# A change to a kernel

A Trainium2 kernel in Tile for eight cores. Each change is traced through the code before it is run; then its result is given, and at the end why.

## The inputs

From the reference program:

~~~python
kernel_name = 'mk_macaron_d1_jaxref_r8_a60bdd'
~~~

The reference program's inputs, by name, type and shape, before any split over the cores:

~~~text
L0_attn_x: bfloat16 [1, 2048, 128]
L0_attn_wq: bfloat16 [128, 128]
L0_attn_w_down: bfloat16 [128, 64]
L0_attn_wk_up: bfloat16 [64, 128]
L0_attn_wv_up: bfloat16 [64, 128]
L0_attn_wo: bfloat16 [128, 128]
L0_ffn_in_proj_w: bfloat16 [384, 128]
L0_ffn_in_proj_b: bfloat16 [384]
L0_ffn_out_proj_w: bfloat16 [128, 128]
L0_ffn_out_proj_b: bfloat16 [128]
L0_ffn_ln1_g: bfloat16 [128]
L0_ffn_ln1_b: bfloat16 [128]
L0_ffn_ln2_g: bfloat16 [128]
L0_ffn_ln2_b: bfloat16 [128]
L0_ffn_wg: bfloat16 [128, 8]
L0_ffn_w1: bfloat16 [8, 128, 512]
L0_ffn_b1: bfloat16 [8, 512]
L0_ffn_w2: bfloat16 [8, 512, 128]
L0_ffn_b2: bfloat16 [8, 128]
~~~

## The kernel

This version passes the check below.

~~~python
import numpy as np
import ml_dtypes
import concourse.bass as bass
from concourse import mybir
from contextlib import ExitStack
BF = mybir.dt.bfloat16
F32 = mybir.dt.float32
U32 = mybir.dt.uint32
ALU = mybir.AluOpType
AF = mybir.ActivationFunctionType
ALL = [list(range(8))]
CORES = ("core_a", "core_b", "hbm")
SCALE = float(1.0 / np.sqrt(np.float32(8.0)))
def input_shard_spec():
    return {
        "L0_ffn_w1": (CORES, None, None),
        "L0_ffn_w2": (CORES, None, None),
        "L0_ffn_b1": (CORES, None),
        "L0_ffn_b2": (CORES, None),
    }
def _shared_table():
    p = np.arange(128)
    ident = np.eye(128)
    center = np.eye(128) - 1.0 / 128
    both = []
    for j in (p % 4, p // 2 % 4):
        both.append(((j[:, None] == j[None]) & (p[:, None] < p[None])).astype(float))
        both.append((j[:, None] == np.arange(4)[None]).astype(float))
    perm = np.zeros((128, 128))
    perm[p, p // 8 * 8 + p % 4 * 2 + p // 4 % 2] = 1
    head = (p[:, None] // 8 % 8 == np.arange(8)[None]).astype(float)
    iota = np.tile(np.arange(8.0), (128, 1))
    return np.concatenate([ident, center, both[0], both[2], perm, both[1], both[3], head, iota], 1).astype(np.float32)
def _core_table():
    p = np.arange(128)
    inv = 1.0 / 10000.0 ** (np.arange(0, 8, 2, dtype=np.float32) / 8)
    freq = inv[(p % 8) // 2]
    out = np.zeros((8, 128, 896), np.float32)
    for c in range(8):
        for a in range(2):
            tok = ((4 * a + p % 4) * 256 + 32 * c + p // 4).astype(np.float32)
            ang = (tok[None] * freq[:, None]).astype(np.float32)
            out[c, :, a * 256 : a * 256 + 128] = np.cos(ang)
            out[c, :, a * 256 + 128 : a * 256 + 256] = np.sin(ang)
        out[c, 0, 512:640] = np.where(p // 16 > c, -30000.0, 0.0)
        out[c, 64, 512:640] = out[c, 0, 512:640]
        for f, jj in enumerate((p % 4, p // 2 % 4)):
            for r in range(8):
                for j in range(4):
                    out[c, r * 4 + j, 640 + 128 * f : 768 + 128 * f] = (j < jj) | ((j == jj) & (r < c))
    return out
def kernel(tc, ins, outs):
    nc = tc.nc
    I = {k.replace("L0_ffn_", "").replace("L0_attn_", "a_"): v for k, v in ins.items()}
    out = outs[0]
    bf = ml_dtypes.bfloat16
    shared_d = nc.inline_tensor(_shared_table().astype(bf), name="shared_tab")
    core_d = nc.inline_tensor(_core_table().astype(bf), name="core_tab")
    E = mybir.EngineType
    with ExitStack() as es:
        es.enter_context(tc.manual_schedule(engines={E.PE, E.Activation, E.DVE, E.Pool}))
        wp = es.enter_context(tc.sbuf_pool(name="wp", bufs=1))
        sp = es.enter_context(tc.sbuf_pool(name="sp", bufs=2))
        pp = es.enter_context(tc.sbuf_pool(name="pp", bufs=10))
        early = es.enter_context(ExitStack())
        psP = early.enter_context(tc.psum_pool(name="psP", bufs=7))
        psW = early.enter_context(tc.psum_pool(name="psW", bufs=1))
        psS = psA = psM = None
        def W(shape, dt=BF, name=None):
            return wp.tile(shape, dt, name=name)
        def M(dt=F32, wide=True):
            n = 512 if dt == F32 else 1024
            if psS is None:
                return psP.tile([128, n], dt, name="p", tag="p")
            if wide:
                return psS.tile([128, 2 * n], dt, name="S", tag="S")
            return psM.tile([128, n], dt, name="m", tag="m")
        sh = W([128, 664], BF, "sh")
        nc.scalar.dma_start(out=sh[:], in_=shared_d[:, :])
        ident, center, perm = sh[:, 0:128], sh[:, 128:256], sh[:, 512:640]
        before = sh[:, 256:384], sh[:, 384:512]
        page = sh[:, 640:644], sh[:, 644:648]
        head, iota = sh[:, 648:656], sh[:, 656:664]
        wv_s, ow_s = W([128, 128], BF, "wv_s"), W([128, 128], BF, "ow_s")
        nc.scalar.dma_start(out=ow_s[:], in_=I["out_proj_w"][:, :])
        nc.scalar.dma_start(out=wv_s[:], in_=I["in_proj_w"][256:384, :])
        w1_s, w2_s = W([128, 512], BF, "w1_s"), W([128, 4, 128], BF, "w2_s")
        nc.scalar.preload_act_table_set("natural_log_exp_and_others")
        pid = nc.sync.partition_id()
        xv = I["a_x"][0].rearrange("(a j r i) d -> r a i j d", a=2, r=8, i=32)
        x_in = []
        for a in range(2):
            t = W([128, 128], BF, f"x{a}")
            nc.sync.dma_start(out=t[:], in_=xv[bass.ds(pid, 1), a])
            x_in.append(t)
            if a == 0:
                nc.sync.dma_start(out=w1_s[:], in_=I["w1"][0])
                nc.sync.dma_start(out=w2_s[:], in_=I["w2"][0].rearrange("(f p) k -> p f k", p=128))
        ct = W([128, 896], BF, "ct")
        nc.sync.dma_start(out=ct[:], in_=core_d[bass.ds(pid, 1)].rearrange("o p f -> (o p) f"))
        maskK, prior = ct[:, 512:640], (ct[:, 640:768], ct[:, 768:896])
        rowsO, rowsG, rowsB = (W([128, 128], BF, "rows" + n) for n in "OGB")
        for t in (rowsO, rowsG, rowsB):
            nc.vector.memset(t[:], 0.0)
        nc.gpsimd.dma_start(out=rowsO[0:1, :], in_=I["in_proj_b"][256:384].unsqueeze(0))
        nc.gpsimd.dma_start(out=rowsO[1:2, :], in_=I["out_proj_b"][:].unsqueeze(0))
        nc.gpsimd.dma_start(out=rowsG[0:1, :], in_=I["ln1_g"][:].unsqueeze(0))
        nc.gpsimd.dma_start(out=rowsG[1:2, :], in_=I["ln1_b"][:].unsqueeze(0))
        nc.gpsimd.dma_start(out=rowsB[0:4, :], in_=I["b1"][0].rearrange("(f p) -> f p", p=128))
        nc.gpsimd.dma_start(out=rowsB[4:5, :], in_=I["b2"][:, :])
        nc.gpsimd.dma_start(out=rowsB[5:6, :], in_=I["ln2_g"][:].unsqueeze(0))
        nc.gpsimd.dma_start(out=rowsB[6:7, :], in_=I["ln2_b"][:].unsqueeze(0))
        eps = W([128, 1], F32, "eps")
        nc.vector.memset(eps[:], 1e-5)
        mhalf = W([128, 1], F32, "mhalf")
        nc.vector.memset(mhalf[:], -0.5)
        warm_s = W([128, 512], BF, "warm_s")
        nc.vector.memset(warm_s[:], 0.0)
        ones = W([128, 128], BF, "ones")
        nc.vector.memset(ones[:], 1.0)
        onesH = W([128, 4, 32], BF, "onesH")
        nc.vector.memset(onesH[:], 0.0)
        for hh in range(4):
            nc.vector.memset(onesH[:, hh, 8 * hh : 8 * hh + 8], 1.0)
        wg_s = W([128, 8], BF, "wg_s")
        nc.sync.dma_start(out=wg_s[:], in_=I["wg"][:, :])
        wq_s, wd_s = W([128, 128], BF, "wq_s"), W([128, 64], BF, "wd_s")
        wkv_s, wo_s = W([64, 2, 128], BF, "wkv_s"), W([128, 128], BF, "wo_s")
        nc.sync.dma_start(out=wd_s[:], in_=I["a_w_down"][:, :])
        nc.sync.dma_start(out=wkv_s[:, 0, :], in_=I["a_wk_up"][:, :])
        nc.sync.dma_start(out=wkv_s[:, 1, :], in_=I["a_wv_up"][:, :])
        nc.sync.dma_start(out=wq_s[:], in_=I["a_wq"][:, :])
        nc.sync.dma_start(out=wo_s[:], in_=I["a_wo"][:, :])
        W12all = W([128, 8, 128], BF, "W12all")
        b12all = W([128, 128], BF, "b12all")
        Call = [[W([128, 8], BF, f"C{f}{a}") for a in range(2)] for f in range(2)]
        Kall = [W([128, 8, 128], BF, f"K{a}") for a in range(2)]
        Vall = [W([128, 8, 128], BF, f"V{a}") for a in range(2)]
        Fall = [W([64, 8, 2, 128], BF, f"F{a}") for a in range(3)]
        nc.gpsimd.memset(b12all[:].bitcast(F32), 0.0)
        for f in range(2):
            for a in range(2):
                nc.vector.memset(Call[f][a][:], 0.0)
        ohT = [[W([128, 128], BF, f"ohT{f}{a}") for a in range(2)] for f in range(2)]
        for f in range(2):
            for a in range(2):
                nc.gpsimd.memset(ohT[f][a][:].bitcast(F32), 0.0)
        shared_outs = [W12all, b12all, *Call[0], *Call[1], *Kall, *Vall, *Fall]
        cc = es.enter_context(
            tc.collective(replica_groups=ALL, shared_outs=[t[:] for t in shared_outs], sems=13)
        )
        sem_of = {id(t): cc.sems[n] for n, t in enumerate(shared_outs)}
        def gather(dst, src, pattern, to=None, **kw):
            s = sem_of[id(dst)]
            inc = 0
            for t, f in zip(to or [dst[:]], src if isinstance(src, list) else [src]):
                inc += cc.remote_dma_broadcast_einops(t, f, remote_sem=s, repeat=pattern, **kw)
            cc.wait_inc(s, inc, acquire=[dst[:]])
        Qf = [W([128, 2, 4, 128], BF, f"Qf{a}") for a in range(2)]
        Vp = [W([128, 8, 4, 4, 32], BF, f"Vp{a}") for a in range(2)]
        for n in range(3):
            nc.vector.memset(Vp[0][:, 2 * n : 2 * n + 2], 0.0)
        nc.gpsimd.memset(Vp[1][:].rearrange("p x g h c -> p (x g h c)").bitcast(F32), 0.0)
        ident32 = W([128, 128], F32, "ident32")
        nc.vector.tensor_copy(ident32[:], ident)
        center32 = W([128, 128], F32, "center32")
        nc.vector.tensor_copy(center32[:], center)
        perm32 = W([128, 128], F32, "perm32")
        nc.gpsimd.tensor_copy(perm32[:], perm)
        head32 = W([128, 8], F32, "head32")
        nc.gpsimd.tensor_copy(head32[:], head)
        iota32 = W([128, 8], U32, "iota32")
        nc.vector.tensor_copy(iota32[:], iota)
        owT = W([128, 128], BF, "owT")
        M1 = W([128, 128], F32, "M1")
        cols = W([128, 2], F32, "cols")
        biasbc = W([128, 128], F32, "biasbc")
        g1c, b1c = cols[:, 0:1], cols[:, 1:2]
        def row(rows, n):
            return ident[:, n : n + 1].to_broadcast([128, 128]), rows[:]
        wg32 = W([128, 8], F32, "wg32")
        w12, b12 = W([128, 128], BF, "w12"), W([1, 128], BF, "b12")
        rep = W([128, 4, 128], F32, "rep")
        g1b, b1b, g2h, b2h = (rep[:, n, :] for n in range(4))
        wqk = W([128, 4, 128], BF, "wqk")
        wvv = W([128, 128], BF, "wvv")
        def fold():
            owT_p = M(BF)
            nc.tensor.transpose(owT_p[:, 0:128], ow_s[:], ident)
            nc.vector.tensor_copy(owT[:], owT_p[:, 0:128])
            wf_p = M()
            nc.tensor.matmul(wf_p[:, 0:128], wv_s[:], owT[:], start=True, stop=True)
            G = W([128, 128], F32, "G")
            nc.vector.tensor_tensor(G[:], wf_p[:, 0:128], ident32[:], op=ALU.add)
            nc.vector.memset(Vp[0][:, 6:8], 0.0)
            yield
            M1_p = M()
            nc.tensor.matmul(M1_p[:, 0:128], center32[:], G[:], start=True, stop=True)
            nc.vector.tensor_copy(M1[:], M1_p[:, 0:128])
            yield
            rowsO_p = M(BF)
            nc.tensor.transpose(rowsO_p[:, 0:128], rowsO[:], ident)
            bvb = W([128, 1], BF, "bvb")
            nc.scalar.copy(bvb[:], rowsO_p[:, 0:1])
            bias_p = M()
            nc.tensor.matmul(bias_p[:, 0:128], bvb[:].to_broadcast([128, 128]), owT[:], start=True, stop=False)
            nc.tensor.matmul(bias_p[:, 0:128], *row(rowsO, 1), start=False, stop=True)
            nc.scalar.copy(biasbc[:], bias_p[:, 0:128])
            yield
        def expert():
            w1T_p = M(BF)
            for f in range(4):
                nc.tensor.transpose(w1T_p[:, f * 128 : f * 128 + 128], w1_s[:, f * 128 : f * 128 + 128], ident)
            w1T = W([128, 512], BF, "w1T")
            nc.scalar.copy(w1T[:], w1T_p[:, 0:512])
            yield
            w12_p = M()
            for f in range(4):
                nc.tensor.matmul(w12_p[:, 0:128], w1T[:, f * 128 : f * 128 + 128], w2_s[:, f, :], start=f == 0, stop=f == 3)
            nc.scalar.copy(w12[:], w12_p[:, 0:128])
            gather(W12all, w12[:], "R p f -> S p R f")
            yield
            rowsG_p = M(BF)
            nc.tensor.transpose(rowsG_p[:, 0:128], rowsG[:], ident)
            nc.scalar.copy(cols[:], rowsG_p[:, 0:2])
            nc.scalar.copy(wg32[:], wg_s[:])
            yield
        def biases():
            colB_p = M(BF)
            nc.tensor.transpose(colB_p[:, 0:128], rowsB[:], ident)
            colsb = W([128, 4], BF, "colsb")
            nc.scalar.copy(colsb[:], colB_p[:, 0:4])
            yield
            rep_p = M()
            for n, src in enumerate((row(rowsG, 0), row(rowsG, 1), row(rowsB, 5), row(rowsB, 6))):
                nc.tensor.matmul(rep_p[:, n * 128 : n * 128 + 128], *src, start=True, stop=True)
            yield
            b12_p = M()
            for f in range(4):
                nc.tensor.matmul(b12_p[0:1, 0:128], colsb[:, f : f + 1], w2_s[:, f, :], start=f == 0, stop=False)
            nc.tensor.matmul(b12_p[0:1, 0:128], ident[:, 4:5], rowsB[:], start=False, stop=True)
            yield
            nc.scalar.copy(b12[:], b12_p[0:1, 0:128])
            gather(b12all, b12[:], "R p f -> S (R p) f", to=[b12all[0:8]])
            yield
            nc.scalar.copy(rep[:, 0:2, :].rearrange("p a b -> p (a b)"), rep_p[:, 0:256])
            nc.scalar.mul(rep[:, 2:4, :].rearrange("p a b -> p (a b)"), rep_p[:, 256:512], 0.5)
            yield
        def kweights():
            wdT_p = M(BF)
            nc.tensor.transpose(wdT_p[0:64, 0:128], wd_s[:], ident)
            wdT = W([64, 128], BF, "wdT")
            nc.scalar.copy(wdT[:], wdT_p[0:64, 0:128])
            yield
            wkv_p = M()
            nc.tensor.matmul(wkv_p[:, 0:256], wdT[:], wkv_s[:].rearrange("p a b -> p (a b)"), start=True, stop=True)
            nc.scalar.copy(wvv[:], wkv_p[:, 128:256])
            nc.scalar.copy(wqk[:, 0, :], wkv_p[:, 0:128])
            nc.scalar.copy(wqk[:, 2, :], wq_s[:])
            yield
            for w in (0, 2):
                pair = lambda n: wqk[:, n, :].rearrange("p (m two) -> p m two", two=2)
                nc.scalar.mul(pair(w + 1)[:, :, 0], pair(w)[:, :, 1], -1.0)
                nc.scalar.copy(pair(w + 1)[:, :, 1], pair(w)[:, :, 0])
            yield
        def moments(src, nm):
            s6 = sp.tile([128, 6], F32, name="s6")
            nc.vector.bn_stats(s6[:], src)
            mv = sp.tile([128, 2], F32, name="mv" + nm)
            nc.vector.bn_aggr(mv[:], s6[:])
            return mv
        def rsqrt(mv, nm, pool):
            r = sp.tile([128, 1], F32, name="r" + nm)
            if pool:
                nc.gpsimd.tensor_tensor(r[:], mv[:, 1:2], eps[:], op=ALU.add)
                nc.gpsimd.tensor_tensor(r[:], r[:], mhalf[:], op=ALU.pow)
            else:
                nc.scalar.activation(r[:], mv[:, 1:2], AF.Ln, bias=eps[:])
                nc.scalar.activation(r[:], r[:], AF.Exp, scale=-0.5)
            return r[:]
        def ffn(f, a, xin, dst, shadow, pool):
            def m(dt=F32):
                return M(dt, wide=not shadow)
            def rstd(mv, nm, bit):
                return rsqrt(mv, nm, pool & bit)
            def copy(o, i):
                if shadow and f:
                    nc.vector.tensor_copy(o, i)
                else:
                    nc.scalar.copy(o, i)
            if f == 0:
                xT_p = m(BF)
                nc.tensor.transpose(xT_p[:, 0:128], xin, ident)
                xT = sp.tile([128, 128], F32, name="xT")
                nc.scalar.copy(xT[:], xT_p[:, 0:128])
                yield 0
                mv0 = moments(xin, "0")
                yield
                r0 = rstd(mv0, "0", 1)
                yield
                z = m()
                nc.tensor.matmul(z[:, 0:128], xT[:], M1[:], start=True, stop=True)
            else:
                On = xin
                at_p, z = m(), None
                nc.tensor.matmul(at_p[:, 0:128], perm32[:], x1[a][:], start=True, stop=False)
                if not shadow:
                    z = m()
                    nc.tensor.matmul(z[:, 0:128], x1T[a][:], M1[:], start=True, stop=False)
                yield
                On = On()
                nc.tensor.matmul(at_p[:, 0:128], On, wo32[:], start=False, stop=True)
                if not shadow:
                    nc.tensor.matmul(z[:, 0:128], On, woM1[:], start=False, stop=True)
                yield
                mv0 = moments(at_p[:, 0:128], "0")
                xin = x2[a][:]
                copy(xin, at_p[:, 0:128])
                if shadow:
                    yield
                    z = m()
                    nc.tensor.matmul(z[:, 0:128], x1T[a][:], M1[:], start=True, stop=False)
                    nc.tensor.matmul(z[:, 0:128], On, woM1[:], start=False, stop=True)
                r0 = rstd(mv0, "0", 1)
            yield
            u = sp.tile([128, 128], F32, name="u")
            nc.vector.scalar_tensor_tensor(u[:], z[:, 0:128], r0, biasbc[:], op0=ALU.mult, op1=ALU.add)
            yield 0
            mv1 = moments(u[:], "1")
            m1 = mv1[:, 0:1]
            yield
            r1 = rstd(mv1, "1", 1)
            yield
            n1 = sp.tile([128, 128], F32, name="n1")
            nc.vector.tensor_scalar(n1[:], u[:], m1, r1, op0=ALU.subtract, op1=ALU.mult)
            yield
            nT_p = m()
            nc.tensor.transpose(nT_p[:, 0:128], n1[:], ident32[:])
            yield
            yT = sp.tile([128, 128], F32, name="yT")
            nc.vector.tensor_scalar(yT[:], nT_p[:, 0:128], g1c, b1c, op0=ALU.mult, op1=ALU.add)
            yield
            lg = m()
            nc.tensor.matmul(lg[:, 0:8], yT[:], wg32[:], start=True, stop=True)
            yield 0
            yTb = sp.tile([128, 128], BF, name="yTb")
            (nc.vector.tensor_copy if shadow else nc.scalar.copy)(yTb[:], yT[:])
            yield
            wideP = not shadow
            def experts(h, P):
                nc.tensor.matmul(P, yTb[:], W12all[:, 4 * h : 4 * h + 4, :].rearrange("p e k -> p (e k)"), start=True, stop=True)
            if wideP:
                P = []
                for h in range(2):
                    if h:
                        yield 0
                    P.append(m()[:, 0:512])
                    experts(h, P[h])
                P = [t.rearrange("p (e k) -> p e k", e=4) for t in P]
                yield
            mx = sp.tile([128, 8], F32, name="mx")
            nc.vector.max(mx[:], lg[:, 0:8])
            yield 0
            ix = sp.tile([128, 8], U32, name="ix")
            nc.vector.max_index(ix[:], mx[:], lg[:, 0:8])
            yield 0
            oh = sp.tile([128, 8], BF, name="oh")
            nc.vector.tensor_tensor(oh[:], iota32[:], ix[:, 0:1].to_broadcast([128, 8]), op=ALU.is_equal)
            nmx = sp.tile([128, 1], F32, name="nmx")
            nc.vector.tensor_scalar(nmx[:], mx[:, 0:1], -1.0, None, op0=ALU.mult)
            lgs = lg[:, 0:8]
            if shadow:
                lgs = sp.tile([128, 8], F32, name="lgs")
                nc.vector.tensor_copy(lgs[:], lg[:, 0:8])
                lgs = lgs[:]
            if not shadow:
                oh32 = sp.tile([128, 8], F32, name="oh32")
                nc.vector.tensor_tensor(oh32[:], iota32[:], ix[:, 0:1].to_broadcast([128, 8]), op=ALU.is_equal)
            yield
            cnt = M(wide=False)
            nc.tensor.matmul(cnt[0:4, 0:8], page[f], oh[:], start=True, stop=True)
            cs = sp.tile([4, 8], BF, name="cs")
            nc.vector.tensor_copy(cs[:], cnt[0:4, 0:8])
            gather(Call[f][a], cs[:], "R p f -> S (R p) f", to=[Call[f][a][0:32]])
            yield 0
            ohT_p = cnt[:, 128:256]
            nc.tensor.matmul(ohT_p[0:8, 0:128], oh[:], ident, start=True, stop=True)
            yield
            pm = [sp.tile([128, 4, 128], BF, name=f"pm{h}") for h in range(2)]
            def chosen(h, P):
                nc.vector.tensor_tensor(
                    pm[h][:], P, oh[:, 4 * h : 4 * h + 4].unsqueeze(2).to_broadcast([128, 4, 128]), op=ALU.mult
                )
            if not shadow:
                for e in range(4):
                    nc.scalar.mul(pm[1][:, e, :], P[1][:, e, :], oh32[:, 4 + e : 5 + e])
                yield 0
                chosen(0, P[0][:, 0:4, :])
                yield
            ex = sp.tile([128, 8], F32, name="ex")
            es_ = sp.tile([128, 1], F32, name="es_")
            nc.scalar.activation(ex[:], lgs, AF.Exp, bias=nmx[:], accum_out=es_[:])
            yield 0
            nc.vector.tensor_copy(ohT[f][a][0:8, :], ohT_p[0:8, 0:128])
            yield 0
            y1 = sp.tile([128, 128], F32, name="y1")
            nc.gpsimd.tensor_tensor(y1[:], n1[:], g1b, op=ALU.mult)
            nc.gpsimd.tensor_tensor(y1[:], y1[:], b1b, op=ALU.add)
            xb = sp.tile([128, 128], F32, name="xb")
            nc.gpsimd.tensor_tensor(xb[:], xin, b2h, op=ALU.add)
            gate = sp.tile([128, 1], F32, name="gate")
            nc.vector.reciprocal(gate[:], es_[:])
            og = sp.tile([128, 8], F32, name="og")
            nc.vector.tensor_tensor(og[:], oh[:], gate[:].to_broadcast([128, 8]), op=ALU.mult)
            yield
            if shadow:
                for h in range(2):
                    P = m()
                    experts(h, P[:, 0:512])
                    yield
                    chosen(h, P[:, 0:512].rearrange("p (e k) -> p e k", e=4))
                    yield
            osel_p = m()
            for e in range(8):
                nc.tensor.matmul(osel_p[:, 0:128], ident, pm[e // 4][:, e % 4, :], start=e == 0, stop=False)
            nc.tensor.matmul(osel_p[:, 0:128], ohT[f][a][:], b12all[:], start=False, stop=True)
            if shadow:
                yield
                osel = sp.tile([128, 128], F32, name="osel")
                nc.vector.tensor_copy(osel[:], osel_p[:, 0:128])
                osel = osel[:]
            else:
                osel = osel_p[:, 0:128]
            yield
            loc = M(wide=False)
            nc.tensor.matmul(loc[:, 0:8], before[f], oh[:], start=True, stop=False)
            if a == 1:
                nc.tensor.matmul(loc[:, 0:8], ones[:], Call[f][0][:], start=False, stop=False)
            nc.tensor.matmul(loc[:, 0:8], prior[f], Call[f][a][:], start=False, stop=True)
            yield
            kj = sp.tile([128, 8], F32, name="kj")
            gk = sp.tile([128, 1], F32, name="gk")
            nc.vector.scalar_tensor_tensor(kj[:], loc[:, 0:8], 256.0, og[:], op0=ALU.is_lt, op1=ALU.mult, accum_out=gk[:])
            yield 0
            u2 = sp.tile([128, 128], F32, name="u2")
            nc.vector.scalar_tensor_tensor(u2[:], osel, gk[:], y1[:], op0=ALU.mult, op1=ALU.add)
            yield 0
            mv2 = moments(u2[:], "2")
            m2 = mv2[:, 0:1]
            yield
            r2 = rstd(mv2, "2", 2)
            yield 0
            t = sp.tile([128, 128], F32, name="t")
            nc.vector.scalar_tensor_tensor(t[:], u2[:], m2, g2h, op0=ALU.subtract, op1=ALU.mult)
            yield
            nc.vector.scalar_tensor_tensor(dst, t[:], r2, xb[:], op0=ALU.mult, op1=ALU.add)
            yield
        x1 = [W([128, 128], F32, f"x1{a}") for a in range(2)]
        x2 = [W([128, 128], F32, f"x2{a}") for a in range(2)]
        x1T = [W([128, 128], F32, f"x1T{a}") for a in range(2)]
        wo32, woM1 = W([128, 128], F32, "wo32"), W([128, 128], F32, "woM1")
        y3 = [W([128, 128], BF, f"y3{a}") for a in range(2)]
        def qkv(a, shadow):
            def m(dt=F32):
                return M(dt, wide=not shadow)
            mv3 = moments(x1[a][:], "3")
            m3 = mv3[:, 0:1]
            yield
            r3 = rsqrt(mv3, "3", shadow)
            yield
            xn = sp.tile([128, 128], BF, name="xn")
            nc.vector.tensor_scalar(xn[:], x1[a][:], m3, r3, op0=ALU.subtract, op1=ALU.mult)
            yield
            xT_p = m(BF)
            nc.tensor.transpose(xT_p[:, 0:128], xn[:], ident)
            yield
            xnT = sp.tile([128, 128], BF, name="xnT")
            nc.vector.tensor_copy(xnT[:], xT_p[:, 0:128])
            yield
            k_p, q_p = m(), None if shadow else m()
            if shadow:
                q_p = k_p[:, 256:512]
            for w in range(4):
                dst = k_p[:, w * 128 : w * 128 + 128] if w < 2 else q_p[:, w * 128 - 256 : w * 128 - 128]
                nc.tensor.matmul(dst, wqk[:, w, :], xnT[:], start=True, stop=True)
            v_p = None
            if not shadow:
                v_p = m()
                nc.tensor.matmul(v_p[:, 0:128], xnT[:], wvv[:], start=True, stop=True)
            yield
            cs_ = ct[:, a * 256 : a * 256 + 256]
            abk = sp.tile([128, 256], F32, name="abk")
            nc.vector.tensor_tensor(abk[:], k_p[:, 0:256], cs_, op=ALU.mult)
            kx = sp.tile([128, 128], BF, name="kx")
            nc.vector.tensor_tensor(kx[:], abk[:, 0:128], abk[:, 128:256], op=ALU.add)
            gather(Kall[a], kx[:], "R p t -> S p R t")
            yield 0
            abq = sp.tile([128, 256], F32, name="abq")
            nc.vector.tensor_tensor(abq[:], q_p[:, 0:256], cs_, op=ALU.mult)
            qx = sp.tile([128, 4, 32], BF, name="qx")
            perm = lambda ap: ap.rearrange("p (i j) -> p j i", j=4)
            nc.vector.tensor_tensor(qx[:], perm(abq[:, 0:128]), perm(abq[:, 128:256]), op=ALU.add)
            yield
            if shadow:
                v_p = m()
                nc.tensor.matmul(v_p[:, 0:128], xnT[:], wvv[:], start=True, stop=True)
                yield
            v = sp.tile([128, 128], BF, name="v")
            if shadow:
                nc.vector.tensor_copy(v[:], v_p[:, 0:128])
            else:
                nc.scalar.copy(v[:], v_p[:, 0:128])
            gather(Vall[a], v[:], "R (i jh) f -> S (R i) jh f", sizes={"jh": 8, "i": 16})
            for gl in range(2):
                yield 0
                if gl and a == 0:
                    for hh in range(4):
                        nc.scalar.mul(Qf[a][:, 1, hh, :], qx[:].rearrange("p j i -> p (j i)"), head32[:, 4 + hh : 5 + hh])
                    continue
                nc.vector.tensor_tensor(
                    Qf[a][:, gl, :, :],
                    qx[:].rearrange("p j i -> p (j i)").unsqueeze(1).to_broadcast([128, 4, 128]),
                    head[:, 4 * gl : 4 * gl + 4].unsqueeze(2).to_broadcast([128, 4, 128]),
                    op=ALU.mult,
                )
            yield
            flat = Vp[a][:].rearrange("p x g h c -> p (x g) (h c)")
            vsrc = Vall[a][:].rearrange("p x (g c) -> p (x g) c", g=4)
            for hh in range(4):
                nc.vector.tensor_copy(flat[:, :, 40 * hh : 40 * hh + 8], vsrc[:, :, 8 * hh : 8 * hh + 8])
            yield
        def plan(a):
            blocks = [(b, j, h) for b in range(a + 1) for j in range(4) for h in range(2)]
            units, two = [], []
            for blk in blocks:
                b, j, h = blk
                nj = 4 - j if b == a else 4
                if nj >= 3:
                    units.append(([(blk, 0), (blk, 2)], nj * 128, 1, []))
                    units.append(([(blk, 1), (blk, 3)], nj * 128, 1, [blk]))
                    if len(units) == 4:
                        units[1], units[2] = units[2], units[1]
                elif nj == 2:
                    units.append(([(blk, g) for g in (0, 1, 2, 3)], 256, 2, [blk]))
                else:
                    two.append(blk)
                    if len(two) == 2:
                        units.append(([(bk, g) for g in range(4) for bk in two], 128, 4, list(two)))
            return blocks, units
        def attend(tiles, fill, ended, boost):
            work = []
            for a in tiles:
                blocks, units = plan(a)
                work += [(a, n, blocks, u) for n, u in enumerate(units)]
            where, accs = {}, {}
            def qk(a, n, unit):
                pieces, cols, per, _ = unit
                S = psS.tile([128, 2, 512], F32, name="S", tag="S")
                half = len(pieces) // 2
                if boost(a, n):
                    nc.tensor.matmul(S[:, 0, :], ones[:], warm_s[:], start=True, stop=True)
                for step in range(2):
                    for q0 in range(half):
                        for q in (q0, q0 + half):
                            blk, g = pieces[q]
                            b, j, h = blk
                            diag = b == a
                            if step and not diag:
                                continue
                            rows = slice(0, 64) if g < 2 else slice(64, 128)
                            dst = S[:, q // per, (q % per) * cols : (q % per) * cols + cols]
                            if step == 0:
                                nc.tensor.matmul(
                                    dst,
                                    Kall[b][rows].rearrange("p r (i x) -> p (r i) x", x=8)[:, :, 4 * h + j],
                                    Qf[a][rows, g % 2, :, 32 * (j if diag else 0) : 128],
                                    start=q % per == 0,
                                    stop=not diag,
                                    skip_group_check=True,
                                )
                            else:
                                nc.tensor.matmul(
                                    dst.rearrange("p (h c) -> p h c", h=4)[:, :, 0:32],
                                    maskK[rows],
                                    ones[rows].rearrange("p (h c) -> p h c", h=4),
                                    start=False,
                                    stop=True,
                                    skip_group_check=True,
                                )
                P = pp.tile([128, 2, 512], BF, name="P")
                nc.scalar.activation(P[:, :, 0 : per * cols], S[:, :, 0 : per * cols], AF.Exp, scale=SCALE)
                for q, (blk, g) in enumerate(pieces):
                    where[(a, blk, g)] = P[:, q // per, (q % per) * cols : (q % per) * cols + cols]
            def pv(a, blk, blocks):
                b, j, h = blk
                first = a not in accs
                if first:
                    accs[a] = psA.tile([128, 4, 128], F32, name="acc", tag="acc")
                j0 = j if b == a else 0
                for which in (1, 0):
                    for hh in range(4):
                        for g in range(4):
                            src = where[(a, blk, g)].rearrange("p (h c) -> p h c", h=4)[:, hh, :]
                            lhsT = Vp[b][:, 4 * h + j, g, hh, :] if which == 0 else onesH[:, hh, :]
                            nc.tensor.matmul(
                                accs[a][32 * g : 32 * g + 32, which, 32 * j0 : 128],
                                lhsT,
                                src,
                                start=first and which == 1 and hh == 0,
                                stop=blk == blocks[-1] and which == 0 and hh == 3,
                                skip_group_check=True,
                            )
                if blk == blocks[-1]:
                    ended(a, accs[a])
            lag = 3
            for m in range(len(work) + lag):
                if m < len(work):
                    a, n, blocks, unit = work[m]
                    qk(a, n, unit)
                if m >= lag:
                    a, n, blocks, unit = work[m - lag]
                    for blk in unit[3]:
                        pv(a, blk, blocks)
                fill(m)
        def normalized(a, acc):
            On = sp.tile([128, 128], F32, name="On")
            R = sp.tile([128, 128], F32, name="R")
            if a == 0:
                nc.vector.reciprocal(R[:], acc[:, 1, :])
            else:
                nc.scalar.activation(R[:], acc[:, 1, :], AF.Ln)
                nc.scalar.activation(R[:], R[:], AF.Exp, scale=-1.0)
            nc.vector.tensor_tensor(
                On[:].rearrange("p (i j two) -> p j i two", j=4, two=2),
                acc[:, 0, :].rearrange("p (j i two) -> p j i two", j=4, two=2),
                R[:].rearrange("p (j i two) -> p j i two", j=4, two=2),
                op=ALU.mult,
            )
            return On[:]
        def later():
            woT_p = M(BF, False)
            nc.tensor.transpose(woT_p[:, 0:128], wo_s[:], ident)
            woT = W([128, 128], F32, "woT")
            nc.vector.tensor_copy(woT[:], woT_p[:, 0:128])
            nc.gpsimd.tensor_copy(wo32[:], wo_s[:])
            yield
            for a in range(2):
                t = M(wide=False)
                nc.tensor.matmul(t[:, 0:128], x1[a][:], perm32[:], start=True, stop=True)
                nc.vector.tensor_copy(x1T[a][:], t[:, 0:128])
                yield
            w_p = M(wide=False)
            nc.tensor.matmul(w_p[:, 0:128], woT[:], M1[:], start=True, stop=True)
            nc.vector.tensor_copy(woM1[:], w_p[:, 0:128])
            yield
        def finish(a):
            ov = out[0].rearrange("(a j r i two) d -> a i j r (two d)", a=2, r=8, i=16, two=2)[a]
            if a == 0:
                gather(Fall[0], y3[0][:], "R (ij two) f -> S ij R two f", sizes={"two": 2})
                nc.sync.dma_start(out=ov, in_=Fall[0][:].rearrange("p r two d -> p r (two d)"))
                return
            for h, eng in ((0, nc.sync), (1, nc.scalar)):
                F = Fall[1 + h]
                gather(F, y3[1][64 * h : 64 * h + 64], "R (ij two) f -> S ij R two f", to=[F[32 * h : 32 * h + 32]], sizes={"two": 2})
            for h, eng in ((0, nc.sync), (1, nc.scalar)):
                F = Fall[1 + h]
                eng.dma_start(out=ov[8 * h : 8 * h + 8], in_=F[32 * h : 32 * h + 32].rearrange("p r two d -> p r (two d)"))
        def run(gen):
            for _ in gen:
                pass
        def chain(*gens):
            for g in gens:
                yield from g
        def zipped(g0, g1, lead):
            n = 0
            for _ in g0:
                n += 1
                if n > lead:
                    next(g1, None)
        scratch = []
        def warm(n, cols=512, to=None):
            if not (scratch or to):
                scratch.append((psA or psW).tile([128, 4, 128], F32, name="acc", tag="acc"))
            for _ in range(n):
                nc.tensor.matmul(
                    (to or scratch[0])[:].rearrange("p a b -> p (a b)")[:, 0:cols], ones[:], warm_s[:, 0:cols], start=True, stop=True
                )
        first = chain(ffn(0, 0, x_in[0][:], x1[0][:], False, 0), qkv(0, False))
        second = chain(ffn(0, 1, x_in[1][:], x1[1][:], False, 0), qkv(1, False))
        steps = {"a": first, "b": second, "f": fold(), "e": expert(), "r": biases(), "k": kweights()}
        def go(order):
            for ch in order:
                if ch.isdigit():
                    warm(int(ch))
                elif ch != " ":
                    next(steps[ch])
        go(
            "62f1f1faaaebabbrarebaarkbeabrb1aa1aabaaabaaabr1aababa1bbbbababaabbbabbakab1b1baababaabbba5akba1abbab3b"
            "abaaa2bbbbabbb4"
        )
        assert all(next(g, None) is None for g in steps.values())
        scratch.clear()
        early.close()
        psA, psM, psS = (
            es.enter_context(tc.psum_pool(name=n, bufs=b, reuse_waits="tile")) for n, b in (("psA", 1), ("psM", 1), ("psS", 3))
        )
        beside = later()
        On = {}
        tail = ffn(1, 1, lambda: On[1], y3[1][:], False, 0)
        def ended(a, acc):
            nonlocal beside
            if a == 1:
                coarse(tail)
                pre = psM.tile([128, 4, 128], F32, name="m", tag="m")
                warm(4, to=pre)
            On[a] = normalized(a, acc)
            if a == 0:
                beside = chain(beside, iter((None,)), ffn(1, 0, lambda: On[0], y3[0][:], True, 3))
        def coarse(g):
            while next(g, None) == 0:
                pass
        attend((0, 1), lambda m: m > 3 and coarse(beside), ended, lambda a, n: False)
        run(beside)
        finish(0)
        for n in (0, 0, 2, 3, 0, 2, 0, 1, 0, 0, 0, 0, 1, 0):
            warm(n)
            coarse(tail)
        run(tail)
        finish(1)
~~~

## The check

Each version is built for the chip and then run in the instruction-level simulator with its race detector on. The run must end, and the outputs must be finite and agree with the reference within bounds. A version can fail by a data race, a semaphore race, a deadlock, NaN or inf, wrong values, a read of memory that it has not written, or a refusal by the build. The simulator fills memory that was never written with NaN and refuses most reads of bytes that still belong to an earlier tile. Tile gives a tile its slot at its first write; tiles of one tag take their slots in the order in which the code first writes them, while other ready work may be reordered; a deadlock over slots is found when the kernel is built. The race detector takes semaphore waits and drains, with what follows from them, as order. Queue order serves between TensorE's matmuls and transposes, except in the row-tile case below; on another engine it does not order a compute instruction's write after an earlier compute instruction's read, whatever the distance. It also counts as data races, when nothing orders them, two engines on one PSUM bank and 32-partition quadrant, reads included; two matmuls from different row tiles of one tiling mode into one bank and quadrant; and two Pool instructions in which different Q7 cores both read or both write the same 16 partitions, the cores being counted from each operand's start partition. A wait on an engine's compute instruction covers its earlier compute instructions. Most reads of SBUF or PSUM bytes last written under another tensor's name are refused, padding included.

## Change 1, to the kernel above

~~~diff
--- before.py
+++ after.py
@@ -10,6 +10,7 @@
 AF = mybir.ActivationFunctionType
 ALL = [list(range(8))]
 CORES = ("core_a", "core_b", "hbm")
+LIMIT = 64.0
 SCALE = float(1.0 / np.sqrt(np.float32(8.0)))
 def input_shard_spec():
     return {
@@ -42,7 +43,7 @@
             ang = (tok[None] * freq[:, None]).astype(np.float32)
             out[c, :, a * 256 : a * 256 + 128] = np.cos(ang)
             out[c, :, a * 256 + 128 : a * 256 + 256] = np.sin(ang)
-        out[c, 0, 512:640] = np.where(p // 16 > c, -30000.0, 0.0)
+        out[c, 0, 512:640] = np.where(p // 16 > c, -1e30, 0.0)
         out[c, 64, 512:640] = out[c, 0, 512:640]
         for f, jj in enumerate((p % 4, p // 2 % 4)):
             for r in range(8):
@@ -145,9 +146,14 @@
         for f in range(2):
             for a in range(2):
                 nc.gpsimd.memset(ohT[f][a][:].bitcast(F32), 0.0)
-        shared_outs = [W12all, b12all, *Call[0], *Call[1], *Kall, *Vall, *Fall]
+        Bnd = W([128, 8, 4], BF, "Bnd")
+        Call2 = [[None, None], [W([128, 8], BF, f"D{a}") for a in range(2)]]
+        Fall2 = [W([64, 8, 2, 128], BF, f"H{a}") for a in range(2)]
+        for a in range(2):
+            nc.vector.memset(Call2[1][a][:], 0.0)
+        shared_outs = [W12all, b12all, *Call[0], *Call[1], *Kall, *Vall, *Fall, Bnd, *Call2[1], *Fall2]
         cc = es.enter_context(
-            tc.collective(replica_groups=ALL, shared_outs=[t[:] for t in shared_outs], sems=13)
+            tc.collective(replica_groups=ALL, shared_outs=[t[:] for t in shared_outs], sems=len(shared_outs))
         )
         sem_of = {id(t): cc.sems[n] for n, t in enumerate(shared_outs)}
         def gather(dst, src, pattern, to=None, **kw):
@@ -278,7 +284,7 @@
                 nc.scalar.activation(r[:], mv[:, 1:2], AF.Ln, bias=eps[:])
                 nc.scalar.activation(r[:], r[:], AF.Exp, scale=-0.5)
             return r[:]
-        def ffn(f, a, xin, dst, shadow, pool):
+        def ffn(f, a, xin, dst, shadow, pool, Call=Call):
             def m(dt=F32):
                 return M(dt, wide=not shadow)
             def rstd(mv, nm, bit):
@@ -460,6 +466,8 @@
         x1T = [W([128, 128], F32, f"x1T{a}") for a in range(2)]
         wo32, woM1 = W([128, 128], F32, "wo32"), W([128, 128], F32, "woM1")
         y3 = [W([128, 128], BF, f"y3{a}") for a in range(2)]
+        kxs = [W([128, 128], BF, f"kx{a}") for a in range(2)]
+        qxs = [W([128, 4, 32], BF, f"qx{a}") for a in range(2)]
         def qkv(a, shadow):
             def m(dt=F32):
                 return M(dt, wide=not shadow)
@@ -491,13 +499,13 @@
             cs_ = ct[:, a * 256 : a * 256 + 256]
             abk = sp.tile([128, 256], F32, name="abk")
             nc.vector.tensor_tensor(abk[:], k_p[:, 0:256], cs_, op=ALU.mult)
-            kx = sp.tile([128, 128], BF, name="kx")
+            kx = kxs[a]
             nc.vector.tensor_tensor(kx[:], abk[:, 0:128], abk[:, 128:256], op=ALU.add)
             gather(Kall[a], kx[:], "R p t -> S p R t")
             yield 0
             abq = sp.tile([128, 256], F32, name="abq")
             nc.vector.tensor_tensor(abq[:], q_p[:, 0:256], cs_, op=ALU.mult)
-            qx = sp.tile([128, 4, 32], BF, name="qx")
+            qx = qxs[a]
             perm = lambda ap: ap.rearrange("p (i j) -> p j i", j=4)
             nc.vector.tensor_tensor(qx[:], perm(abq[:, 0:128]), perm(abq[:, 128:256]), op=ALU.add)
             yield
@@ -547,7 +555,7 @@
                     if len(two) == 2:
                         units.append(([(bk, g) for g in range(4) for bk in two], 128, 4, list(two)))
             return blocks, units
-        def attend(tiles, fill, ended, boost):
+        def attend(tiles, fill, ended, negmax=None):
             work = []
             for a in tiles:
                 blocks, units = plan(a)
@@ -557,8 +565,6 @@
                 pieces, cols, per, _ = unit
                 S = psS.tile([128, 2, 512], F32, name="S", tag="S")
                 half = len(pieces) // 2
-                if boost(a, n):
-                    nc.tensor.matmul(S[:, 0, :], ones[:], warm_s[:], start=True, stop=True)
                 for step in range(2):
                     for q0 in range(half):
                         for q in (q0, q0 + half):
@@ -575,9 +581,19 @@
                                     Kall[b][rows].rearrange("p r (i x) -> p (r i) x", x=8)[:, :, 4 * h + j],
                                     Qf[a][rows, g % 2, :, 32 * (j if diag else 0) : 128],
                                     start=q % per == 0,
-                                    stop=not diag,
+                                    stop=not diag and not negmax,
                                     skip_group_check=True,
                                 )
+                                for jq in range(j if diag else 0, 4) if negmax else ():
+                                    c0 = 32 * (jq - (j if diag else 0))
+                                    nc.tensor.matmul(
+                                        dst.rearrange("p (h c) -> p h c", h=4)[:, :, c0 : c0 + 32],
+                                        ident32[0:16, 4 * jq + g : 4 * jq + g + 1].to_broadcast([16, 128]),
+                                        negmax[a][0:16, :].rearrange("p (h c) -> p h c", h=4),
+                                        start=False,
+                                        stop=not diag and jq == 3,
+                                        skip_group_check=True,
+                                    )
                             else:
                                 nc.tensor.matmul(
                                     dst.rearrange("p (h c) -> p h c", h=4)[:, :, 0:32],
@@ -653,6 +669,63 @@
             nc.tensor.matmul(w_p[:, 0:128], woT[:], M1[:], start=True, stop=True)
             nc.vector.tensor_copy(woM1[:], w_p[:, 0:128])
             yield
+        def bounds():
+            bnd = W([128, 4], BF, "bnd")
+            for n, t in enumerate((qxs[0][:].rearrange("p j i -> p (j i)"), kxs[0][:], qxs[1][:].rearrange("p j i -> p (j i)"), kxs[1][:])):
+                nc.vector.tensor_reduce(bnd[:, n : n + 1], t, op=ALU.max, apply_absolute_value=True, axis=mybir.AxisListType.X)
+            gather(Bnd, bnd[:], "R p c -> S p R c")
+            yield
+            top = W([128, 4], F32, "top")
+            nc.vector.tensor_reduce(top[:], Bnd[:].rearrange("p r c -> p c r"), op=ALU.max, axis=mybir.AxisListType.X)
+            both = W([128, 2], F32, "both")
+            nc.vector.tensor_tensor(both[:], top[:, 0:2], top[:, 2:4], op=ALU.max)
+            prod = W([128, 1], F32, "prod")
+            nc.vector.tensor_tensor(prod[:], both[:, 0:1], both[:, 1:2], op=ALU.mult)
+            yield
+            b_p = M(wide=False)
+            for n in range(2):
+                nc.tensor.matmul(b_p[0:1, 8 * n : 8 * n + 8], prod[64 * n : 64 * n + 64], head32[64 * n : 64 * n + 64], start=True, stop=True)
+            yield
+            worst = W([1, 1], F32, "worst")
+            nc.vector.tensor_reduce(worst[:], b_p[0:1, 0:16], op=ALU.max, axis=mybir.AxisListType.X)
+            nc.vector.tensor_scalar(unsafe[:], worst[:], LIMIT / SCALE, None, op0=ALU.is_gt)
+            yield
+        def rowmax(a):
+            top = sp.tile([128, 2, 16], F32, name="rowtop")
+            for j in range(4):
+                for g in range(4):
+                    rows = slice(0, 64) if g < 2 else slice(64, 128)
+                    qc = sp.tile([128, 4, 32], BF, name="qc")
+                    nc.vector.tensor_copy(qc[rows], Qf[a][rows, g % 2, :, 32 * j : 32 * j + 32])
+                    q = qc[rows].rearrange("p h i -> p (h i)")
+                    for b in range(a + 1):
+                        S = M()
+                        if b < a:
+                            for h in range(2):
+                                nc.tensor.matmul(
+                                    S[:, 512 * h : 512 * h + 512], q, Kall[b][rows, 4 * h : 4 * h + 4, :], start=True, stop=True
+                                )
+                            n = 1024
+                        else:
+                            n = 256 * (j + 1)
+                            for jj in range(j + 1):
+                                for h in range(2):
+                                    c = 256 * jj + 128 * h
+                                    keys = Kall[b][rows].rearrange("p r (i x) -> p (r i) x", x=8)[:, :, 4 * h + jj]
+                                    nc.tensor.matmul(S[:, c : c + 128], q, keys, start=True, stop=jj < j)
+                                    if jj == j:
+                                        nc.tensor.matmul(S[:, c : c + 128], ones[rows], maskK[rows], start=False, stop=True)
+                        nc.vector.tensor_reduce(top[:, b, 4 * j + g : 4 * j + g + 1], S[:, 0:n], op=ALU.max, axis=mybir.AxisListType.X)
+            if a:
+                nc.vector.tensor_tensor(top[:, 0, :], top[:, 0, :], top[:, 1, :], op=ALU.max)
+            neg = sp.tile([128, 16], F32, name="neg")
+            nc.vector.tensor_scalar(neg[:], top[:, 0, :], -1.0, None, op0=ALU.mult)
+            n_p = M(wide=False)
+            nc.tensor.transpose(n_p[0:16, 0:128], neg[:], ident32[:])
+            negT = sp.tile([16, 128], F32, name=f"negT{a}")
+            nc.vector.tensor_copy(negT[:], n_p[0:16, 0:128])
+            return negT
+        unsafe = W([1, 1], mybir.dt.int32, "unsafe")
         def finish(a):
             ov = out[0].rearrange("(a j r i two) d -> a i j r (two d)", a=2, r=8, i=16, two=2)[a]
             if a == 0:
@@ -704,7 +777,7 @@
         psA, psM, psS = (
             es.enter_context(tc.psum_pool(name=n, bufs=b, reuse_waits="tile")) for n, b in (("psA", 1), ("psM", 1), ("psS", 3))
         )
-        beside = later()
+        beside = chain(later(), bounds())
         On = {}
         tail = ffn(1, 1, lambda: On[1], y3[1][:], False, 0)
         def ended(a, acc):
@@ -712,14 +785,14 @@
             if a == 1:
                 coarse(tail)
                 pre = psM.tile([128, 4, 128], F32, name="m", tag="m")
-                warm(4, to=pre)
+                warm(2, to=pre)
             On[a] = normalized(a, acc)
             if a == 0:
                 beside = chain(beside, iter((None,)), ffn(1, 0, lambda: On[0], y3[0][:], True, 3))
         def coarse(g):
             while next(g, None) == 0:
                 pass
-        attend((0, 1), lambda m: m > 3 and coarse(beside), ended, lambda a, n: False)
+        attend((0, 1), lambda m: m > 3 and coarse(beside), ended)
         run(beside)
         finish(0)
         for n in (0, 0, 2, 3, 0, 2, 0, 1, 0, 0, 0, 0, 1, 0):
@@ -727,3 +800,15 @@
             coarse(tail)
         run(tail)
         finish(1)
+        flag = nc.values_load(unsafe[:], min_val=0, max_val=1)
+        with tc.If(flag > 0):
+            neg = [rowmax(a) for a in range(2)]
+            again = {}
+            def ended2(a, acc):
+                again[a] = normalized(a, acc)
+            attend((0, 1), lambda m: None, ended2, neg)
+            for a in range(2):
+                run(ffn(1, a, lambda: again[a], y3[a][:], False, 0, Call2))
+                gather(Fall2[a], y3[a][:], "R (ij two) f -> S ij R two f", sizes={"two": 2})
+                ov = out[0].rearrange("(a j r i two) d -> a i j r (two d)", a=2, r=8, i=16, two=2)[a]
+                nc.sync.dma_start(out=ov, in_=Fall2[a][:].rearrange("p r two d -> p r (two d)"))
~~~

### Trace

**Step 1. The diff, hunk by hunk.**
- `LIMIT = 64.0`: a new Python constant.
- Mask value -30000 becomes -1e30 in `ct[0 and 64, 512:640]`.
- `Bnd` [128,8,4], `Call2[1]` (D0, D1 [128,8]) and `Fall2` (H0, H1 [64,8,2,128]) join `shared_outs`. `sems` becomes its length.
- `ffn` gains the parameter `Call`.
- `kx` and `qx` move from `sp` to named `wp` tiles.
- `attend` loses `boost`, gains `negmax`, and changes a `stop` flag.
- New: `bounds()`, `rowmax()` and the `unsafe` [1,1] int32 tile.
- `beside = chain(later(), bounds())`. The warm count on `pre` goes from 4 to 2.
- A `values_load` and a `tc.If` holding a second attention and tail.

**Step 2. Semaphore count.** The old list is 1 + 1 + 2 + 2 + 2 + 2 + 3 = 13, which matches `sems=13`. The new list adds 1 + 2 + 2, giving 18, and `sems=len(shared_outs)` gives 18. `sem_of` indexes 0 to 17, so each destination has its own semaphore and `Bnd` shares none.

**Step 3. Mask.** -1e30 is inside the bf16 range. Only rows 0 and 64 of the mask columns are non-zero, so each half contributes -1e30 × 1.0 through `ones[rows]`. The zero rows give 0. The Exp sees about -3.5e29 and gives 0; no inf arises, because 1e30 is far below fp32's maximum. Each query keeps at least its own token unmasked. No fault here.

**Step 4. `kx` and `qx`.** `kx = kxs[a]` is written by `nc.vector.tensor_tensor(kx[:], ...)` and read by the gather, as before. It is written once per `a`, so no reuse exists. `bounds()` reads `qxs` and `kxs` of both tiles, and both `qkv` generators were exhausted before (`assert all(next(g, None) is None ...)`). Every byte has a writer: `kx` has all 128 columns, `qx` all 4×32.

**Step 5. When `bounds()` runs.** `attend` calls `coarse(beside)` for m > 3. `later()` yields four times: once for `woT`, twice for `x1T`, once for `woM1`. So m = 4 to 7 covers `later()`, and m = 8 to 11 runs the four parts of `bounds()`. Tile 0 has units j=0: 4, j=1: 4, j=2: 2, j=3: 1, which is 11, so `ended(0, ...)` falls at m = 13. The `bounds()` instructions are outside `tc.If`: they run always.

**Step 6. `bounds()` parts 1 and 2.** Four `tensor_reduce` calls fill `bnd[:, 0:4]`, with order q0, k0, q1, k1. The gather to "S p R c" fills [128,8,4], all 32 columns. `top` reduces over r. `both` takes the maximum of columns (0,1) and (2,3): column 0 is q, column 1 is k. `prod` is [128,1] F32, fully written. The vector operands all start at partition 0 in SBUF, which is legal.

**Step 7. `bounds()` part 3.** The lines are `b_p = M(wide=False)` and

`nc.tensor.matmul(b_p[0:1, 8 * n : 8 * n + 8], prod[64 * n : 64 * n + 64], head32[64 * n : 64 * n + 64], start=True, stop=True)`.

By hand:
- n = 0: lhsT `prod[0:64]` and rhs `head32[0:64]`, so the row tile starts at 0 with K = 64. The output is `b_p[0:1, 0:8]`.
- n = 1: lhsT `prod[64:128]` and rhs `head32[64:128]`, so the row tile starts at 64 with K = 64. The output is `b_p[0:1, 8:16]`.

`M(wide=False)` with F32 gives a [128,512] tile, exactly one 2 KiB bank. Both outputs lie on partition 0, thus quadrant 0 of the same bank. Both have M = 1, so the tiling mode is the same and only the row tile differs.

Question: does anything order them? They stand back to back on TensorE with no `yield`, no other instruction and no semaphore wait between. The operands `prod` and `head32` were ready before both. The Trainium skill's PSUM page says different row tiles may not access the same bank at the same time, that software must synchronise them, and that two such writes into one bank and quadrant raise the collision error. Disjoint columns 0:8 and 8:16 do not help, because a different address in the same bank and quadrant still collides. The check states that queue order serves TensorE instructions except across row tiles. The pair is therefore unordered: a data race.

**Step 8. Is the same pattern present in the passing attention?** `qk` also uses `rows = slice(0, 64) if g < 2 else slice(64, 128)`, with `dst = S[:, q // per, ...]`. For per = 1 the pieces are g = 0 and 2, giving banks 0 and 1. For per = 2, g = 0,1 land in bank 0 and g = 2,3 in bank 1. For per = 4, eight pieces split the same way. Each row half keeps its own bank there, so that code never makes the pairing of step 7.

**Step 9. The has_written effect in step 7.** Both have `start=True`; the second clears bits over the bank, not data, and neither accumulates. Values alone would survive: `worst` reads `b_p[0:1, 0:16]`, all written. The trouble is the ordering only.

**Step 10. `psM` slot.** `psM` has one buffer. `b_p` is read at m = 11 by `worst` before the tail `ffn` or `pre` needs the slot. No slot cycle appears. Dropping two of four warm matmuls on `pre` removes no wait, and `boost` was always False.

**Step 11. The conditional part.** `unsafe` is written in the last part of `bounds()`, and `run(beside)` has exhausted it before `values_load`. Each core gathers the same `Bnd`, so the flag agrees across cores. The threshold is 64 × sqrt(8), about 181; whether the drawn inputs stay below it is not printed. In `rowmax`, each `S` is used with one `rows` half, so no row-tile pairing arises inside one tile. The `negmax` matmuls use rows 0:16, a different row size from the 64-row ones; for g ≥ 2 they share bank 1 with rows 64:128. This matters only if the branch is taken. How the builder treats a collective within `tc.If` is not shown.

**Step 12. Weighing.** The pair of matmuls into `b_p` is unconditional, adjacent and unordered on every schedule, and it is met before the branch. Build refusals around `tc.If` or `values_load` remain possible but rest on unseen behaviour. The forecast is a data race: two row tiles writing one PSUM bank and quadrant in `bounds()`.

Verdict before the run: it fails with a data race (chance of passing: 7 in 100).

### Result

The version failed with a data race.

~~~text
concourse.bass_interp.WorkerRaceCondition: Worker process crashed during simulation: 1 (exit code 1), 2 (exit code 1), 4 (exit code 1), 5 (exit code 1), 6 (exit code 1), 7 (exit code 1), 8 (exit code 1)
Worker 1 raised bass_rust.PsumBankConflict: PSUM bank conflict (core 0): PE WRITE(m_899) and the earlier PE WRITE(m_899) both use PSUM bank 1, partitions 0-31, and nothing orders them: the earlier instruction is PE instruction #601 and engine PE is only synchronized with PE instructions through #408. PSUM collision: two Tensor Engine matmuls from different row tiles (stationary operands at SBUF partitions 0 and 64, tiling mode 64x32) write the same PSUM bank quadrant (partitions 0-0 and 0-0) without ordering. The PE array runs different row tiles of one tiling mode concurrently; on trn2 this i [cut]
Prior Instruction I-900 :  PE Matmult wait:S[DVE_88]>=112 out=[dt.float32@m_899_set:[[512, 1], [1, 8]]] in=[dt.float32@head32_219_set:[[8, 64], [1, 8]], dt.float32@prod_846_set:[[1, 64], [1, 1]]] start_tensor_calc=True stop_tensor_calc=True tile_size=(64, 32) tile_position=(0, 0)  layer=timed_kernel
Current Instruction I-901 :  PE Matmult out=[dt.float32@m_899_set+8:[[512, 1], [1, 8]]] in=[dt.float32@head32_219_set+512:[[8, 64], [1, 8]], dt.float32@prod_846_set+64:[[1, 64], [1, 1]]] start_tensor_calc=True stop_tensor_calc=True tile_size=(64, 32) tile_position=(64, 0)  update:S[PE_88]+=34 layer=timed_kernel
Prior Instruction Traceback:
File "kernel.py", line 795, in kernel
attend((0, 1), lambda m: m > 3 and coarse(beside), ended)
File "kernel.py", line 640, in attend
fill(m)
File "kernel.py", line 795, in <lambda>
attend((0, 1), lambda m: m > 3 and coarse(beside), ended)
File "kernel.py", line 793, in coarse
while next(g, None) 
~~~

## Trying a fix

Step 7 found this fault. Its n = 0 and n = 1 matmuls are I-900 and I-901, tile_position (0, 0) and (64, 0), both tile_size (64, 32), writing m_899 in bank 1. One 128-row product against a block-separated head table yields all 16 sums without a second row tile.

~~~diff
--- before.py
+++ after.py
@@ -680,10 +680,13 @@
             both = W([128, 2], F32, "both")
             nc.vector.tensor_tensor(both[:], top[:, 0:2], top[:, 2:4], op=ALU.max)
+            halves = W([128, 16], F32, "halves")
+            nc.vector.memset(halves[:], 0.0)
+            for n in range(2):
+                nc.vector.tensor_copy(halves[64 * n : 64 * n + 64, 8 * n : 8 * n + 8], head32[64 * n : 64 * n + 64])
             prod = W([128, 1], F32, "prod")
             nc.vector.tensor_tensor(prod[:], both[:, 0:1], both[:, 1:2], op=ALU.mult)
             yield
             b_p = M(wide=False)
-            for n in range(2):
-                nc.tensor.matmul(b_p[0:1, 8 * n : 8 * n + 8], prod[64 * n : 64 * n + 64], head32[64 * n : 64 * n + 64], start=True, stop=True)
+            nc.tensor.matmul(b_p[0:1, 0:16], prod[:], halves[:], start=True, stop=True)
             yield
             worst = W([1, 1], F32, "worst")
~~~

One instruction now writes b_p[0:1, 0:16]. The zeros in halves keep the two groups of eight sums apart, so the bound and threshold stay as they were. The new tile holds 64 bytes of data per partition. The build had already reached simulation. What remains is a later race in the conditional part, whose negmax matmuls mix 16-row and 64-row operands in one bank, though not in one tiling mode. A pass is likely. Chance of passing: 77 in 100.

The patched version passed the check.

The run confirms that the patched version builds and passes; it was not run on a chip. The patch cures the fault: a single 128-row matmul leaves no second row tile to order, and the zeros in `halves` keep the 16 sums. It adds a memset and two copies on the Vector engine and gives up no part of the change. The run does not show whether the branch executed.

## Why change 1 failed

The deciding rule is in the check, and the Trainium skill's PSUM page supports it: queue order does not separate two row tiles of one tiling mode in one bank and quadrant, and disjoint columns do not help. Nothing protected these lines before the change, which brought in all of `bounds()`.

A chip is exposed too: the PSUM page measured error 1004 for such pairs at four or more fp32 columns, and eight are written here. This kernel on a chip: not run.

The trace in hindsight. The forecast of the trace was right, and step 7 decided it. Step 8 is only incomplete: for per = 1 half of the units hold g = 1 and 3, which split between the two banks in the same way. Recounted, these hold: 13 and 18 semaphores (step 2), 11 units with `ended` at m = 13 (step 5), one bank for `b_p` (step 7) and banks kept apart by row half (step 8).

Step 12's doubt about a build refusal around `tc.If` or `values_load` is settled: the patched version keeps both and builds. The same build answers step 11's question about a collective within `tc.If`. Step 11 left two further points open. Whether the inputs stay under the threshold is not printed. The `negmax` matmuls beside rows 64:128 are kept by the patched version, so they did not fail its run; whether the branch executed there is not shown.

To carry over. When a change issues matmuls from different row tiles of one tiling mode, such as operands on partitions 0:64 and 64:128, check that their outputs do not share a PSUM bank and quadrant, or that a semaphore wait or an explicit drain orders them, since neither queue order nor disjoint columns separates different row tiles.
